# A change to a kernel

A Trainium2 kernel in raw Bass. Each change is traced through the code before it is run; then its result is given, and at the end why.

## The inputs

From the reference program:

~~~python
kernel_name = 'mk_metaformer_d1_conv_nhwc768_r2_ca2980'
~~~

The reference program's inputs, by name, type and shape:

~~~text
x: float32 [1, 48, 48, 384]
L0_conv_qkv_w: float32 [384, 1152]
L0_conv_qkv_b: float32 [1152]
L0_conv_proj_w: float32 [384, 384]
L0_conv_proj_b: float32 [384]
L0_conv_rel_pos_h: float32 [95, 32]
L0_conv_rel_pos_w: float32 [95, 32]
L0_ffn_Wg: float32 [384, 8]
L0_ffn_bg: float32 [8]
L0_ffn_W1: float32 [8, 384, 1536]
L0_ffn_b1: float32 [8, 1536]
L0_ffn_W2: float32 [8, 1536, 384]
L0_ffn_b2: float32 [8, 384]
~~~

## The kernel

This version passes the check below. Parts that the changes do not touch are left out, as marked.

~~~python
from contextlib import ExitStack
import concourse.bass as bass
from concourse import mybir
F32 = mybir.dt.float32
F32R = mybir.dt.float32r
ACT = mybir.ActivationFunctionType
ALU = mybir.AluOpType
AX = mybir.AxisListType
P = 128
SIDE = 48
S = SIDE * SIDE
C = 384
KC = C // P
HEADS = 12
HD = C // HEADS
TILES = S // P
TB = 384
# ... lines 18 to 26 left out
def phase_qkv(nc, x, qkv_w, qkv_b, qkv_b_t, qk_hi_d, qk_lo_d, v_d):
    GT = 6
    with ExitStack() as ctx:
        def sb(name, shape, dt=F32):
            return ctx.enter_context(nc.sbuf_tensor(name, shape, dt))
        def sem(name):
            return ctx.enter_context(nc.semaphore(name))
# ... lines 34 to 52 left out
        v_sb = sb("v_sb", [P, HEADS, TILES, VW], F32R)
# ... lines 54 to 71 left out
        lo_ok = sem("lo_ok")
# ... lines 73 to 81 left out
        def _(sp):
# ... lines 83 to 88 left out
            with sp.Fori(0, BLOCKS // 2) as i:
                for par in range(2):
                    blk = 2 * i + par
                    sp.wait_ge(hi_ok, OPB * blk + QK_TILES)
                    sp.wait_ge(lo_ok, OPB * blk + QK_TILES)
# ... lines 94 to 98 left out
            sp.wait_ge(lo_ok, OPB * BLOCKS)
            for h in range(HEADS):
# ... lines 101 to 103 left out
            sp.wait_ge(v_out, 16 * HEADS)
        @block.gpsimd
        def _(pool):
            for par in range(2):
                pool.sem_inc(st_out[par], 32)
# ... lines 109 to 114 left out
        def _(act):
# ... lines 116 to 120 left out
            with act.Fori(0, BLOCKS // 2) as i:
# ... lines 122 to 135 left out
        def _(dve):
            dve.sem_inc(vf_ok, TPB)
# ... lines 138 to 146 left out
            for g in range(TILES // GT):
# ... lines 148 to 162 left out
                if g == 0:
                    dve.wait_ge(w_hi_ok, 1)
                    dve.tensor_tensor(w_lo[:], w_raw[:], w_hi[:].bitcast(F32), ALU.subtract).then_inc(w_lo_ok, 1)
            with dve.Fori(0, BLOCKS // 2) as i:
                for par in range(2):
                    blk = 2 * i + par
                    for t in range(TPB):
                        tile = bass.ds(TPB * blk + t, 1)
                        last = dve.tensor_scalar(xn[par][:, t, :], x_sb[:, tile, :].rearrange("p a c -> p (a c)"),
                                                 mv[:, tile, 0:1].rearrange("p a c -> p (a c)"), rstd[:, tile],
                                                 ALU.subtract, ALU.mult)
                    last.then_inc(xn_ok, 1)
                    dve.wait_ge(xt_hi_ok, blk + 1)
                    dve.tensor_tensor(xt_lo[par][:], ps_t[:, :, 0:TB], xt_hi[par][:].bitcast(F32),
                                      ALU.subtract).then_inc(xt_lo_ok, 1)
                    for m in range(QK_TILES):
                        dve.wait_ge(hi_ok, OPB * blk + m + 1)
                        dve.scalar_tensor_tensor(qk_lo[par][:, m, :], ps_y[:, m % 3, 0:TB], b_qk[:, m:m + 1],
                                                 qk_hi[par][:, m, :].bitcast(F32), ALU.add, ALU.subtract).then_inc(lo_ok, 1)
# ... lines 182 to 184 left out
                    for t in range(TPB):
                        dve.wait_ge(hi_ok, OPB * blk + QK_TILES + t + 1)
                        tile = bass.ds(TPB * blk + t, 1)
                        dve.tensor_tensor(v_sb[:, :, tile, HD:2 * HD],
                                          v_f[:, t, :].rearrange("p (h a d) -> p h a d", a=1, d=HD),
                                          v_sb[:, :, tile, 0:HD].bitcast(F32), ALU.subtract).then_inc(lo_ok, 1)
        @block.tensor
        def _(pe):
            pe.wait_ge(ident_ok, 2)
            pe.wait_ge(w_lo_ok, 1)
            with pe.Fori(0, BLOCKS // 2) as i:
                for par in range(2):
# ... lines 197 to 205 left out
                    for m in range(QK_TILES):
                        if m < 3:
                            pe.wait_ge(vf_ok, TPB * blk + m + 1)
                        else:
                            pe.wait_ge(lo_ok, OPB * blk + m - 2)
# ... lines 211 to 216 left out
                    for t in range(TPB):
                        pe.wait_ge(lo_ok, OPB * blk + t + 4)
# ... lines 219 to 224 left out
def phase_rel(nc, rel_t, qk_hi_d, qk_lo_d, rel_hi_d, rel_lo_d):
    with ExitStack() as ctx:
        def sb(name, shape, dt=F32):
            return ctx.enter_context(nc.sbuf_tensor(name, shape, dt))
        def sem(name):
            return ctx.enter_context(nc.semaphore(name))
# ... lines 231 to 235 left out
        GROUPS = HEADS // HPT
# ... lines 237 to 255 left out
        def _(sp):
            for r in range(3):
                sp.dma_start(tab_raw[r * HD:(r + 1) * HD, :, :], rel_t.rearrange("a d n -> d a n")).then_inc(tab_in, 16)
            with sp.Fori(0, GROUPS) as g:
# ... lines 260 to 268 left out
                        sp.dma_start(d[bass.ds(g * HPT, HPT), a * SIDE:(a + 1) * SIDE, :].rearrange("h r n -> r h n"),
                                     o[a][:].bitcast(F32)).then_inc(r_out[a], 16)
            for a in range(2):
                sp.wait_ge(r_out[a], 32 + 32 * GROUPS)
        @block.gpsimd
        def _(pool):
            for a in range(2):
                pool.sem_inc(r_out[a], 32)
            pool.sem_inc(ps_ok, 1)
            pool.memset(neg_lo[:], 0.0).then_inc(mask_ok, 1)
            pool.wait_ge(mask_ok, 1)
            pool.memset(neg_lo[HD:2 * HD, :], -1.0).then_inc(mask_ok, 1)
        @block.tensor
        def _(pe):
            pe.wait_ge(tab_ok, 1)
            with pe.Fori(0, GROUPS) as g:
                pe.wait_ge(q_in, 48 * g + 48)
                for f in range(FILLS):
                    a, bank = f // (FILLS // 2), f % BANKS
                    pe.wait_ge(r_lo, FILLS * g + f + 1)
                    for n in range(CPB):
                        c = (f * CPB + n) % SIDE
                        own = slice(c, S, SIDE) if a == 0 else slice(c * SIDE, (c + 1) * SIDE)
                        last = pe.matmul(ps[0:SIDE, bank, n * NQ:(n + 1) * NQ],
                                         tab[:, a, SIDE - 1 - c:REL - c], q_sb[:, :, own], start=True, stop=True)
                    last.then_inc(ps_ok, 1)
        def places(o, f):
            c = f * CPB % SIDE
            v = o[:].rearrange("r h (y x) -> r h y x", x=SIDE)
            if f < FILLS // 2:
                return v[:, :, :, c:c + CPB].rearrange("r h y c -> r c h y")
            return v[:, :, c:c + CPB, :].rearrange("r h c x -> r c h x")
        def results(bank):
            return ps[0:SIDE, bank, 0:CPB * NQ].rearrange("r (c h y) -> r c h y", c=CPB, h=HPT)
        @block.scalar
        def _(act):
            act.wait_ge(tab_in, 48)
            act.copy(tab_hi[:], tab_raw[:]).then_inc(tab_hi_ok, 1)
            with act.Fori(0, GROUPS) as g:
                for f in range(FILLS):
                    a = f // (FILLS // 2)
                    if f % (FILLS // 2) == 0:
                        act.wait_ge(r_out[a], 32 * g + 32)
                    act.wait_ge(ps_ok, FILLS * g + f + 2)
                    act.copy(places(out_hi[a], f), results(f % BANKS)).then_inc(r_hi, 1)
        @block.vector
        def _(dve):
            dve.sem_inc(r_lo, BANKS)
            dve.wait_ge(mask_ok, 2)
            dve.wait_ge(tab_hi_ok, 1)
            dve.scalar_tensor_tensor(tab[:], tab_hi[:].bitcast(F32), neg_lo[0:K3, :], tab_raw[:], ALU.mult, ALU.add).then_inc(tab_ok, 1)
            with dve.Fori(0, GROUPS) as g:
                for f in range(FILLS):
                    a = f // (FILLS // 2)
                    dve.wait_ge(r_hi, FILLS * g + f + 1)
                    dve.tensor_tensor(places(out_lo[a], f), results(f % BANKS), places(out_hi[a], f).bitcast(F32),
                                      ALU.subtract).then_inc(r_lo, 1)
QB = 2 * TB
QBLOCKS = S // QB
VARIANTS = TILES // 3
# ... lines 329 to 335 stand in the diff
    with ExitStack() as ctx:
        def sb(name, shape, dt=F32):
            return ctx.enter_context(nc.sbuf_tensor(name, shape, dt))
        def sem(name):
            return ctx.enter_context(nc.semaphore(name))
        query_hi = [sb(f"query_hi{i}", [P, S], F32R) for i in range(2)]
        key_hi = [sb(f"key_hi{i}", [P, S], F32R) for i in range(2)]
        query_rest = [sb(f"query_rest{i}", [TOP, VARIANTS, QB], F32R) for i in range(QBLOCKS)]
        key_rest = [sb(f"key_rest{i}", [TOP, S], F32R) for i in range(2)]
        val = [sb(f"val{i}", [P, TILES, VW], F32R) for i in range(2)]
        p_hi = [sb(f"p_hi{i}", [P, 2, TB], F32R) for i in range(RING)]
        p_lo = [sb(f"p_lo{i}", [P, 2, TB], F32R) for i in range(RING)]
        p_f = [sb(f"p_f{i}", [P, 2, TB]) for i in range(2)]
        hot_hi = sb("hot_hi", [P, S])
        hot_rest = sb("hot_rest", [P, S])
        ident = sb("ident2", [P, P])
        mx = [sb(f"mx{i}", [P, 6, 3]) for i in range(QBLOCKS)]
        neg_m = [sb(f"neg_m{i}", [P, 6]) for i in range(QBLOCKS)]
        neg_mt = [sb(f"neg_mt{i}", [6, P], F32R) for i in range(QBLOCKS)]
        o_t = [sb(f"o_t{i}", [VW, 2, TB]) for i in range(2)]
        ps_s = ctx.enter_context(nc.psum_tensor("ps_s", [P, 4, 512], F32))
        ps_m = ctx.enter_context(nc.psum_tensor("ps_m", [P, 2, 512], F32))
        ps_o = ctx.enter_context(nc.psum_tensor("ps_o", [P, 2, 512], F32))
        hot_ok = sem("hot_ok")
        hot_hi_ok = sem("hot_hi_ok")
        hot_rest_ok = sem("hot_rest_ok")
        hi_in = [sem(f"hi_in{i}") for i in range(2)]
        kv_in = [sem(f"kv_in{i}") for i in range(2)]
        rest_in = [sem(f"rest_in{i}") for i in range(QBLOCKS)]
        m_out = sem("m_out")
# ... lines 366 to 372 stand in the diff
        neg_ok = sem("neg_ok")
        turned = sem("turned2")
        negt_ok = sem("negt_ok")
        acc_a = sem("acc_a")
        acc_d = sem("acc_d")
        ot_out = [sem(f"ot_out{i}") for i in range(2)]
        block = ctx.enter_context(nc.Block())
        loop_heads = HEADS - 2
        def chunk_at(h, par, k):
# ... lines 382 to 387 stand in the diff
            return None if b is None or (last and b < 2) else b
        @block.sync
        def _(sp):
            def load_hi(h, par):
                rows = bass.ds(h * HD, HD)
                krows = bass.ds(C + h * HD, HD)
                sp.dma_start(key_hi[par][0:HD, :].bitcast(F32), qk_hi_d[krows, :]).then_inc(hi_in[par], 16)
                sp.dma_start(query_hi[par][0:HD, :].bitcast(F32), qk_hi_d[rows, :]).then_inc(hi_in[par], 16)
                sp.dma_start(query_hi[par][HD:P, :].bitcast(F32), rel_hi_d[bass.ds(h, 1), :, :].rearrange("a r n -> (a r) n")).then_inc(hi_in[par], 16)
            def load_kv(h, par):
                krows = bass.ds(C + h * HD, HD)
                sp.dma_start(key_rest[par][0:HD, :].bitcast(F32), qk_hi_d[krows, :]).then_inc(kv_in[par], 16)
                sp.dma_start(key_rest[par][HD:2 * HD, :].bitcast(F32), qk_lo_d[krows, :]).then_inc(kv_in[par], 16)
                sp.dma_start(val[par][:].bitcast(F32).rearrange("p t w -> p (t w)"), v_d[bass.ds(h, 1), :, :].rearrange("a p n -> (a p) n")).then_inc(kv_in[par], 16)
            def load_rest(h, b):
                rows = bass.ds(h * HD, HD)
                dst = query_rest[b]
                cols = slice(b * QB, (b + 1) * QB)
                def shared(src):
                    return src.rearrange("r (a n) -> r a n", a=1).broadcast_to([src.shape[0], VARIANTS, QB])
                rel = rel_lo_d[bass.ds(h, 1), :, cols].rearrange("a r n -> (a r) n")
                sp.dma_start(dst[0:HD, :, :].bitcast(F32), shared(qk_lo_d[rows, cols])).then_inc(rest_in[b], 16)
                sp.dma_start(dst[HD:2 * HD, :, :].bitcast(F32), shared(qk_hi_d[rows, cols])).then_inc(rest_in[b], 16)
                sp.dma_start(dst[2 * HD:2 * HD + SIDE, :, :].bitcast(F32), shared(rel[0:SIDE, :])).then_inc(rest_in[b], 16)
                sp.dma_start(dst[2 * HD + SIDE:TOP - 1, :, :].bitcast(F32),
                             rel[SIDE:2 * SIDE, :].rearrange("(v r) n -> r v n", r=VROWS)).then_inc(rest_in[b], 16)
            def load_max(h, b):
                row = m_d[bass.ds(h, 1), b * QB:(b + 1) * QB]
                sp.wait_ge(negt_ok, QBLOCKS * h + b + 1)
                sp.dma_start(row.rearrange("a (t p) -> (a t) p", p=P), neg_mt[b][:].bitcast(F32)).then_inc(m_out, 16)
                sp.wait_ge(m_out, 16 * (QBLOCKS * h + b + 1))
                sp.dma_start(query_rest[b][TOP - 1:TOP, :, :].bitcast(F32),
                             row.rearrange("r (a n) -> r a n", a=1).broadcast_to([1, VARIANTS, QB])).then_inc(rest_in[b], 16)
            def store(h, par, b):
                g = (QBLOCKS * par + b) % 2
                sp.wait_ge(acc_a, QBLOCKS * h + b + 2)
                sp.wait_ge(acc_d, QBLOCKS * h + b + 2)
                sp.dma_start(ot_d[bass.ds(h, 1), :, b * QB:(b + 1) * QB].rearrange("a r n -> (a r) n"),
                             o_t[g][:].rearrange("r c n -> r (c n)")).then_inc(ot_out[g], 16)
            def head(h, par, last=False):
                if not last:
                    sp.wait_ge(s_ok, UNITS * h + LEAD)
                    load_hi(h + 1, 1 - par)
                load_max(h, 2)
                if not last:
                    sp.wait_ge(pv_ok, UNITS * h + RING)
                    load_kv(h + 1, 1 - par)
                for b in range(QBLOCKS):
                    if not last:
                        sp.wait_ge(s_ok, UNITS * h + TILES * (b + 1))
                        load_rest(h + 1, b)
                    store(h, par, b)
                    if not last and b < 2:
                        load_max(h + 1, b)
            sp.wait_ge(hot_hi_ok, 2)
            load_hi(0, 0)
            sp.wait_ge(hot_rest_ok, 2)
            load_kv(0, 0)
            for b in range(QBLOCKS):
                load_rest(0, b)
            for b in range(2):
                load_max(0, b)
            with sp.Fori(0, loop_heads // 2) as i:
                for par in range(2):
                    head(2 * i + par, par)
            head(HEADS - 2, 0)
            head(HEADS - 1, 1, last=True)
            for g in range(2):
                sp.wait_ge(ot_out[g], 16 + 16 * QBLOCKS * HEADS // 2)
        @block.gpsimd
        def _(pool):
            for g in range(2):
                pool.sem_inc(ot_out[g], 16)
            n = 0
            def made(ins):
                nonlocal n
                n += 1
                ins.then_inc(hot_ok, 1)
                pool.wait_ge(hot_ok, n)
            def fill_where(m, base, pattern):
                view = m[:].rearrange("p (y x) -> p y x", x=SIDE) if len(pattern) == 2 else m[:].rearrange("p (v y x) -> p v y x", y=VROWS, x=SIDE)
                made(pool.affine_select(out=view, in_=view, compare_op=ALU.not_equal, fill=1.0, base=base,
                                        pattern=pattern, channel_multiplier=1))
            made(pool.memset(hot_hi[:], 0.0))
            fill_where(hot_hi, -HD, [[0, SIDE], [-1, SIDE]])
            fill_where(hot_hi, -(HD + SIDE), [[-1, SIDE], [0, SIDE]])
            made(pool.memset(hot_rest[:], 0.0))
            fill_where(hot_rest, -2 * HD, [[0, SIDE], [-1, SIDE]])
            fill_where(hot_rest, -(2 * HD + SIDE), [[0, VARIANTS], [-1, VROWS], [0, SIDE]])
            fill_where(hot_rest, -(TOP - 1), [[0, SIDE], [0, SIDE]])
# ... lines 478 to 483 stand in the diff
                tile = slice(s // 3 * P, (s // 3 + 1) * P)
                for c in range(2):
                    keys = slice(s % 3 * QB + c * TB, s % 3 * QB + (c + 1) * TB)
                    last = pe.matmul(ps[:, c, 0:TB], query_hi[tp][:, tile], key_hi[tp][:, keys], start=True, stop=True)
                last.then_inc(mm_ok, 1)
            def scores(n, par, idx, turn=None):
                b, j = idx // TILES, idx % TILES
                bank = 2 * (idx % 2)
                pe.wait_ge(f_ok, n + 1)
                if turn is not None:
                    pe.transpose(ps_s[0:6, bank, TB:TB + P], neg_m[turn][:], ident[:])
                for c in range(2):
                    pe.matmul(ps_s[:, bank + c, 0:TB], key_hi[par][:, j * P:(j + 1) * P],
                              query_hi[par][:, b * QB + c * TB:b * QB + (c + 1) * TB], start=True, stop=False)
                for c in range(2):
# ... lines 499 to 507 stand in the diff
                                         start=(j == 0 and part is p_hi), stop=(j == TILES - 1 and part is p_lo))
                last.then_inc(pv_ok, 1)
            def head(h, par, last=False):
                for k in range(UNITS):
                    up, idx = unit_at(par, k)
                    if not (last and up != par):
                        turn = turned_at(k, last)
                        if idx == 0:
                            pe.wait_ge(kv_in[up], 48 * ((h + 1) // 2 + 1) if isinstance(h, int) else 48 * (h0 + 1 + par))
                        if idx % TILES == 0:
                            pe.wait_ge(rest_in[idx // TILES], 80 * (h + 1 + (up != par)))
                        if turn is not None:
                            pe.wait_ge(neg_ok, QBLOCKS * (h + (turn < 2)) + turn + 1)
                        scores(UNITS * h + k + LEAD, up, idx, turn)
                    tp, s = chunk_at(h, par, k)
                    if not (last and tp != par):
                        if s == 0:
                            pe.wait_ge(hi_in[tp], 48 * ((h + 1) // 2 + 1) if isinstance(h, int) else 48 * (h0 + 1 + par))
                        pe.wait_ge(mx_ok, UNITS * (h + 1) + k - SHIFT)
                        chunk(tp, s, ps_m)
# ... lines 528 to 534 stand in the diff
                if s >= 3:
                    pe.wait_ge(mx_ok, s - 2)
                chunk(0, s, spare[s % 3])
                for b in range(2):
                    if s == TILES * (b + 1) + 3:
                        if b == 0:
                            pe.wait_ge(hot_ok, 9)
                        pe.wait_ge(neg_ok, b + 1)
                        pe.transpose(ps_o[0:6, b, 0:P], neg_m[b][:], ident[:]).then_inc(turned, 1)
            pe.wait_ge(mx_ok, UNITS - SHIFT)
            pe.wait_ge(kv_in[0], 48)
            pe.wait_ge(rest_in[0], 80)
            for idx in range(LEAD):
                scores(idx, 0, idx)
            pe.wait_ge(negt_ok, 2)
            with pe.Fori(0, loop_heads // 2) as h0:
                for par in range(2):
                    head(2 * h0 + par, par)
            head(HEADS - 2, 0)
# ... lines 554 to 573 stand in the diff
                        act.wait_ge(pv_ok, UNITS * h + k + 1 + RING)
                        act.wait_ge(ot_out[g], out_count(h, par, b))
                        act.copy(o_t[g][:, 0, :], ps_o[0:VW, 0, 0:TB]).then_inc(acc_a, 1)
            def out_count(h, par, b):
                return 16 * ((QBLOCKS * par + b) // 2) + 16 * QBLOCKS * half(h, par) + 16
            def half(h, par):
                return (h - par) // 2 if isinstance(h, int) else h0
            act.wait_ge(hot_ok, 3)
            for i in range(2):
                act.copy(key_hi[i][:], hot_hi[:]).then_inc(hot_hi_ok, 1)
            act.sem_inc(acc_a, 1)
            act.sem_inc(f_ok, 2)
            for b in range(2):
# ... lines 587 to 593 stand in the diff
            head(HEADS - 2, 0)
            head(HEADS - 1, 1, last=True)
        @block.vector
        def _(dve):
            def reduce(count, s, ps):
                dve.wait_ge(mm_ok, count + 1)
                dve.tensor_reduce(mx[s // TILES][:, s // 3 % 6, s % 3:s % 3 + 1], ps[:, :, 0:TB], AX.XY, ALU.max).then_inc(mx_ok, 1)
# ... lines 601 to 618 stand in the diff
                        dve.wait_ge(pv_ok, UNITS * h + k + 1 + RING)
                        dve.wait_ge(ot_out[g], out_count(h, par, b))
                        dve.tensor_copy(o_t[g][:, 1, :], ps_o[0:VW, 1, 0:TB]).then_inc(acc_d, 1)
            def out_count(h, par, b):
                return 16 * ((QBLOCKS * par + b) // 2) + 16 * QBLOCKS * half(h, par) + 16
# ... lines 624 to 630 stand in the diff
                dve.tensor_copy(key_rest[i][:], hot_rest[0:TOP, :]).then_inc(hot_rest_ok, 1)
# ... lines 632 to 638 stand in the diff
            head(HEADS - 2, 0)
            head(HEADS - 1, 1, last=True)
EXPERTS = 8
TOP_K = 2
FF = 4 * C
QUARTERS = 4
FQ = FF // QUARTERS
FC = FQ // P
def phase_proj(nc, x, ot_d, proj_w, proj_b, gate_w, gate_b, x1, xt_hi, xt_lo, comb):
    with ExitStack() as ctx:
        def sb(name, shape, dt=F32):
            return ctx.enter_context(nc.sbuf_tensor(name, shape, dt))
        def sem(name):
            return ctx.enter_context(nc.semaphore(name))
        oh = sb("oh", [P, KC, S])
        ol = sb("ol", [P, KC, S])
        rsum = sb("rsum", [HEADS, S])
        spread = sb("spread", [HEADS, KC, P])
        o_f = [sb(f"o_f{i}", [P, KC, TB]) for i in range(2)]
        o_hi = [sb(f"o_hi{i}", [P, KC, TB], F32R) for i in range(2)]
        o_lo = [sb(f"o_lo{i}", [P, KC, TB], F32R) for i in range(2)]
        w_raw = sb("pw_raw", [P, KC, C])
        w_hi = sb("pw_hi", [P, KC, C], F32R)
        w_lo = sb("pw_lo", [P, KC, C], F32R)
        g_raw = sb("g_raw", [P, KC, EXPERTS])
        g_hi = sb("g_hi", [P, KC, EXPERTS], F32R)
        g_lo = sb("g_lo", [P, KC, EXPERTS], F32R)
        g_b = sb("g_b", [EXPERTS, 1])
        p_b = sb("p_b", [P, C])
        ident = sb("ident3", [P, P])
        stats = sb("stats2", [P, TILES, 6])
        mv = sb("mv2", [P, TILES, 2])
        veps = sb("veps2", [P, TILES])
        root = sb("root2", [P, TILES])
        rstd = sb("rstd2", [P, TILES])
        nt = sb("nt2", [P, TILES])
        xn = [sb(f"xnn{i}", [P, TPB, C]) for i in range(2)]
        logit_t = rsum[0:EXPERTS, :]
        gate = sb("gate", [P, TILES, EXPERTS])
        gate_e = sb("gate_e", [P, TILES, EXPERTS])
        beats = sb("beats", [P, EXPERTS, TILES, EXPERTS])
        rank = sb("rank", [P, TILES, EXPERTS])
        top = sb("top", [P, TILES])
        ps_r = ctx.enter_context(nc.psum_tensor("ps_r", [P, KC, 512], F32))
        ps_y = ctx.enter_context(nc.psum_tensor("ps_y2", [P, TPB, 512], F32))
        ps_g = ctx.enter_context(nc.psum_tensor("ps_g", [P, 2, 512], F32))
        ps_t = [ps_r, ps_y]
        o_in = sem("o_in")
        x_in = sem("x_in2")
        w_in = sem("w_in2")
        const_ok = sem("const_ok")
        w_hi_ok = sem("w_hi_ok2")
        w_lo_ok = sem("w_lo_ok2")
        x_ok = sem("x_ok")
        o_sum = sem("o_sum")
        r_ok = sem("r_ok")
        spread_ok = sem("spread_ok")
        of_ok = sem("of_ok")
        ohi_ok = sem("ohi_ok")
# ... lines 698 to 714 left out
        def _(sp):
# ... lines 716 to 723 left out
            sp.wait_ge(o_in, 16 * (2 * HEADS + 1))
        @block.gpsimd
        def _(pool):
# ... lines 727 to 737 left out
            pool.wait_ge(o_in, 16 * (2 * HEADS + 1))
            with pool.Fori(0, BLOCKS) as b:
# ... lines 740 to 742 left out
        def _(pe):
# ... lines 744 to 751 left out
            with pe.Fori(0, BLOCKS // 2) as i:
# ... lines 753 to 769 left out
            with pe.Fori(0, BLOCKS // 2) as i:
# ... lines 771 to 773 left out
                for par in range(2):
# ... lines 775 to 778 left out
                    for n, (w, v) in enumerate([(g_hi, xt_hi), (g_lo, xt_hi), (g_hi, xt_lo)]):
# ... lines 780 to 789 left out
        def _(act):
# ... lines 791 to 798 left out
            with act.Fori(0, BLOCKS // 2) as i:
# ... lines 800 to 805 left out
            with act.Fori(0, BLOCKS // 2) as i:
# ... lines 807 to 816 left out
        def _(dve):
# ... lines 818 to 822 left out
            dve.sem_inc(x1_ok, TPB)
            dve.sem_inc(of_ok, 1)
            dve.sem_inc(lt_ok, 2)
# ... lines 826 to 830 left out
            dve.tensor_tensor(w_lo[:], w_raw[:], w_hi[:].bitcast(F32), ALU.subtract).then_inc(w_lo_ok, 1)
            dve.tensor_tensor(g_lo[:], g_raw[:], g_hi[:].bitcast(F32), ALU.subtract).then_inc(w_lo_ok, 1)
            dve.wait_ge(o_in, 16 * (2 * HEADS + 1))
# ... lines 834 to 840 left out
            with dve.Fori(0, BLOCKS // 2) as i:
                for par in range(2):
                    normalised(i, par)
                for par in range(2):
                    dve.wait_ge(ohi_ok, 2 * i + par + 1)
                    dve.tensor_tensor(o_lo[par][:], o_f[par][:], o_hi[par][:].bitcast(F32), ALU.subtract).then_inc(olo_ok, 1)
# ... lines 847 to 867 left out
            with dve.Fori(0, BLOCKS // 2) as i:
                for par in range(2):
                    blk = 2 * i + par
                    for t in range(TPB):
                        tile = bass.ds(TPB * blk + t, 1)
                        last = dve.tensor_scalar(xn[par][:, t, :], x1[:, tile, :].rearrange("p a c -> p (a c)"),
                                                 mv[:, tile, 0:1].rearrange("p a c -> p (a c)"), rstd[:, tile],
                                                 ALU.subtract, ALU.mult)
                    last.then_inc(xn_ok, 1)
                for par in range(2):
# ... lines 878 to 880 left out
                    dve.tensor_tensor(xt_lo[:, :, cols], ps_t[par][:, :, 0:TB], xt_hi[:, :, cols].bitcast(F32),
                                      ALU.subtract).then_inc(tlo_ok, 1)
# ... lines 883 to 888 left out
            dve.tensor_tensor(gate[:], logits, over(top[:]), ALU.subtract).then_inc(e_in, 1)
# ... lines 890 to 902 left out
def phase_experts(nc, w1_u, b1_t, w2_u, b2, out, x1, xt_hi, xt_lo, comb):
    with ExitStack() as ctx:
        def sb(name, shape, dt=F32):
            return ctx.enter_context(nc.sbuf_tensor(name, shape, dt))
        def sem(name):
            return ctx.enter_context(nc.semaphore(name))
        WN = KC * FQ
        w1_raw = [sb(f"w1_raw{i}", [P, KC, FQ]) for i in range(2)]
        w2_raw = [sb(f"w2_raw{i}", [P, FC, C]) for i in range(2)]
        w1_hi = [sb(f"w1_hi{i}", [P, KC, FQ], F32R) for i in range(2)]
        w1_lo = [sb(f"w1_lo{i}", [P, KC, FQ], F32R) for i in range(2)]
        w2_hi = [sb(f"w2_hi{i}", [P, FC, C], F32R) for i in range(2)]
        w2_lo = [sb(f"w2_lo{i}", [P, FC, C], F32R) for i in range(2)]
        h_f = sb("h_f", [P, FC, TB])
        h_hi = [sb(f"h_hi{i}", [P, FC, TB], F32R) for i in range(2)]
        h_lo = [sb(f"h_lo{i}", [P, FC, TB], F32R) for i in range(2)]
        b1_sb = sb("b1_sb", [P, EXPERTS * FF // P])
        b2_sb = sb("b2_sb", [P, EXPERTS * C])
        ps_h = ctx.enter_context(nc.psum_tensor("ps_h", [P, FC, 512], F32))
# ... lines 922 to 929 left out
        g_f = sem("g_f_ok")
        g_lo = sem("g_lo_ok")
# ... lines 932 to 936 left out
        UNITS_E = EXPERTS * QUARTERS
        CB2 = C // QUARTERS
        OUT_CREDIT = TILES + 1
        @block.sync
        def _(sp):
            sp.dma_start(b1_sb[:], b1_t).then_inc(b_in, 16)
            sp.dma_start(b2_sb[:], b2.rearrange("(a e) n -> a (e n)", a=1).broadcast_to([P, EXPERTS * C])).then_inc(b_in, 16)
            with sp.Fori(0, UNITS_E // 2) as i:
                for par in range(2):
                    u = 2 * i + par
                    sp.wait_ge(w_ok, u + 1)
                    sp.dma_start(w1_raw[par][:].rearrange("p k n -> p (k n)"), w1_u[bass.ds(u, 1), :, :].rearrange("a p n -> (a p) n")).then_inc(raw_in[par], 16)
                    sp.dma_start(w2_raw[par][:].rearrange("p k n -> p (k n)"), w2_u[bass.ds(u, 1), :, :].rearrange("a p n -> (a p) n")).then_inc(raw_in[par], 16)
            sp.wait_ge(y_free, TPB + UNITS_E * TILES)
            sp.wait_ge(b2_ok, UNITS_E * TILES)
            sp.dma_start(out.rearrange("(t p) c -> p t c", p=P), x1[:]).then_inc(done, 16)
            sp.wait_ge(done, 16)
        @block.gpsimd
        def _(pool):
            pool.sem_inc(w_ok, 2)
            with pool.Fori(0, UNITS_E // 2) as i:
                for par in range(2):
                    u = 2 * i + par
                    pool.wait_ge(raw_in[par], 32 * i + 32)
                    pool.wait_ge(y_ok, TILES * u - TILES + OUT_CREDIT)
                    pool.sem_inc(split_go, 1)
                    pool.tensor_copy(w1_hi[par][:], w1_raw[par][:]).then_inc(w_hi_ok, 1)
                    pool.tensor_copy(w2_hi[par][:], w2_raw[par][:]).then_inc(w_hi_ok, 1)
                    pool.wait_ge(w_hi_ok, 4 * i + 2 * par + 2)
                    pool.tensor_tensor(w1_lo[par][:], w1_raw[par][:], w1_hi[par][:].bitcast(F32), ALU.subtract)
                    pool.tensor_tensor(w2_lo[par][:], w2_raw[par][:], w2_hi[par][:].bitcast(F32), ALU.subtract).then_inc(w_ok, 1)
        @block.tensor
        def _(pe):
            with pe.Fori(0, UNITS_E // 2) as i:
                for w in range(2):
                    with pe.Fori(0, BLOCKS // 2) as j:
                        pe.wait_ge(w_ok, 2 * i + w + 3)
                        for par in range(2):
                            blk = 2 * j + par
                            n = (2 * i + w) * BLOCKS + blk
                            cols = bass.ds(blk * TB, TB)
                            for f in range(FC):
                                pe.wait_ge(g_f, FC * n + f + 1)
                                cut = slice(f * P, (f + 1) * P)
                                for m, (wt, v) in enumerate([(w1_hi, xt_hi), (w1_lo, xt_hi), (w1_hi, xt_lo)]):
                                    for k in range(KC):
                                        last = pe.matmul(ps_h[:, f, 0:TB], wt[w][:, k, cut], v[:, k, cols],
                                                         start=(m + k == 0), stop=(m == 2 and k == KC - 1))
                                last.then_inc(h_ok, 1)
                            for f in range(FC):
                                pe.wait_ge(g_lo, FC * n + f + 1 + FC)
                                for t in range(TPB):
                                    if f == 0:
                                        pe.wait_ge(y_free, TPB * n + t + 1)
                                    cut = slice(t * P, (t + 1) * P)
                                    for m, (v, wt) in enumerate([(h_hi, w2_hi), (h_hi, w2_lo), (h_lo, w2_hi)]):
                                        last = pe.matmul(ps_o[:, t, 0:C], v[par][:, f, cut], wt[w][:, f, :],
                                                         start=(m + f == 0), stop=(m == 2 and f == FC - 1))
                                    if f == FC - 1:
# ... lines 996 to 1003 stand in the diff
                        n = u * BLOCKS + 2 * j + par
                        act.wait_ge(y_ok, TPB * n - TPB + OUT_CREDIT)
                        for f in range(FC):
                            bias = b1_sb[:, bass.ds(FC * u + f, 1)]
                            act.wait_ge(h_ok, FC * n + f + 1)
                            act.activation(h_hi[par][:, f, :], ps_h[:, f, 0:TB], ACT.Gelu, bias=bias).then_inc(g_hi, 1)
                            act.wait_ge(g_lo, FC * n + f + 1)
                            act.activation(h_f[:, f, :], ps_h[:, f, 0:TB], ACT.Gelu, bias=bias).then_inc(g_f, 1)
        @block.vector
        def _(dve):
            dve.sem_inc(g_lo, FC)
            dve.sem_inc(y_ok, OUT_CREDIT)
            dve.sem_inc(y_free, TPB)
            dve.wait_ge(b_in, 32)
            with dve.Fori(0, EXPERTS) as e:
                with dve.Fori(0, QUARTERS) as q:
                    with dve.Fori(0, BLOCKS // 2) as j:
# ... lines 1021 to 1035 stand in the diff
                                weight = comb[:].rearrange("p e t -> p (e t)")[:, bass.ds(e * TILES + TPB * blk + t, 1)]
                                dve.wait_ge(y_ok, TPB * n + t + 1 + OUT_CREDIT)
                                dve.scalar_tensor_tensor(row, ps_o[:, t, 0:C], weight, row, ALU.mult, ALU.add).then_inc(y_free, 1)
def program(nc, x, qkv_w, qkv_b, qkv_b_t, proj_w, proj_b, rel_t, gate_w, gate_b, w1_u, b1_t, w2_u, b2, out):
    def dram(name, shape):
        return nc.dram_tensor(name, shape, F32).ap()
    nc.disable_value_cache = True
    qk_hi_d = dram("qk_hi_d", [2 * C, S])
    qk_lo_d = dram("qk_lo_d", [2 * C, S])
    v_d = dram("v_d", [HEADS, P, TILES * VW])
    rel_hi_d = dram("rel_hi_d", [HEADS, 2 * SIDE, S])
    rel_lo_d = dram("rel_lo_d", [HEADS, 2 * SIDE, S])
    m_d = dram("m_d", [HEADS, S])
    ot_d = dram("ot_d", [HEADS, VW, S])
    phase_qkv(nc, x, qkv_w, qkv_b, qkv_b_t, qk_hi_d, qk_lo_d, v_d)
    phase_rel(nc, rel_t, qk_hi_d, qk_lo_d, rel_hi_d, rel_lo_d)
    phase_attention(nc, qk_hi_d, qk_lo_d, rel_hi_d, rel_lo_d, v_d, m_d, ot_d)
    with ExitStack() as ctx:
        x1 = ctx.enter_context(nc.sbuf_tensor("x1", [P, TILES, C], F32))
        xt_hi = ctx.enter_context(nc.sbuf_tensor("xt_hi", [P, KC, S], F32R))
        xt_lo = ctx.enter_context(nc.sbuf_tensor("xt_lo", [P, KC, S], F32R))
        comb = ctx.enter_context(nc.sbuf_tensor("comb", [P, EXPERTS, TILES], F32))
        phase_proj(nc, x, ot_d, proj_w, proj_b, gate_w, gate_b, x1, xt_hi, xt_lo, comb)
        phase_experts(nc, w1_u, b1_t, w2_u, b2, out, x1, xt_hi, xt_lo, comb)
def kernel(**inputs):
    import numpy as np
    import concourse.bacc as bacc
    from concourse.bass_utils import run_bass_kernel_spmd
    a = {k: np.asarray(v) for k, v in inputs.items()}
    laid = {
        "x": a["x"].reshape(S, C),
        "qkv_w": a["L0_conv_qkv_w"],
        "qkv_b": a["L0_conv_qkv_b"],
        "qkv_b_t": a["L0_conv_qkv_b"].reshape(-1, P).T,
        "proj_w": a["L0_conv_proj_w"],
        "proj_b": a["L0_conv_proj_b"],
        "rel_t": np.stack([a["L0_conv_rel_pos_w"][::-1].T, a["L0_conv_rel_pos_h"][::-1].T]),
        "gate_w": a["L0_ffn_Wg"],
        "gate_b": a["L0_ffn_bg"],
        "w1_u": a["L0_ffn_W1"].reshape(EXPERTS, KC, P, QUARTERS, FQ).transpose(0, 3, 2, 1, 4).reshape(-1, P, KC * FQ),
        "b1_t": a["L0_ffn_b1"].reshape(-1, P).T,
        "w2_u": a["L0_ffn_W2"].reshape(EXPERTS * QUARTERS, FC, P, C).transpose(0, 2, 1, 3).reshape(-1, P, FC * C),
        "b2": a["L0_ffn_b2"],
    }
    laid = {k: np.ascontiguousarray(v) for k, v in laid.items()}
    nc = bacc.Bacc("TRN2", target_bir_lowering=False, num_devices=1)
    aps = {k: nc.dram_tensor(k, v.shape, mybir.dt.from_np(v.dtype), kind="ExternalInput").ap() for k, v in laid.items()}
    out = nc.dram_tensor("out", (S, C), F32, kind="ExternalOutput").ap()
    program(nc, **aps, out=out)
    r = run_bass_kernel_spmd(nc, [laid], core_ids=[0])
    return r.results[0]["out"].reshape(a["x"].shape)
~~~

## The check

Each version is built for the chip and then run in the instruction-level simulator with its race detector on. The run must end, and the outputs must be finite and agree with the reference within bounds. A version can fail by a data race, a semaphore race, a deadlock, NaN or inf, wrong values, a read of memory that it has not written, or a refusal by the build. The simulator fills memory that was never written with NaN and refuses most reads of bytes that still belong to an earlier tile.

## Change 1, to the kernel above

~~~diff
--- before.py
+++ after.py
@@ -329,7 +329,8 @@
 VROWS = SIDE // VARIANTS
 TOP = 2 * HD + SIDE + VROWS + 1
 UNITS = QBLOCKS * TILES
-LEAD = 2
+LEAD = 3
+POOL_EVERY = 6
 SHIFT = 4
 RING = 4
 def phase_attention(nc, qk_hi_d, qk_lo_d, rel_hi_d, rel_lo_d, v_d, m_d, ot_d):
@@ -366,7 +367,8 @@
         s_ok = sem("s_ok")
         hi_ok = sem("p_hi_ok")
         f_ok = sem("f_ok")
-        lo_ok = sem("p_lo_ok")
+        lo_dve = sem("p_lo_dve")
+        lo_pool = sem("p_lo_pool")
         pv_ok = sem("pv_ok")
         mm_ok = sem("mm_ok")
         mx_ok = sem("mx_ok")
@@ -382,6 +384,15 @@
             return (par, UNITS - SHIFT + k) if k < SHIFT else (1 - par, k - SHIFT)
         def unit_at(par, k):
             return (par, k + LEAD) if k + LEAD < UNITS else (1 - par, k + LEAD - UNITS)
+        def lo_done(h, idx):
+            if idx % POOL_EVERY == POOL_EVERY - 1:
+                return lo_pool, UNITS // POOL_EVERY * h + idx // POOL_EVERY + 1
+            return lo_dve, (UNITS - UNITS // POOL_EVERY) * h + idx - idx // POOL_EVERY + 1
+        def low(engine, n, par, idx):
+            r = (2 * par + idx) % RING
+            engine.wait_ge(f_ok, n + 3)
+            engine.tensor_tensor(p_lo[r][:], p_f[idx % 2][:], p_hi[r][:].bitcast(F32),
+                                 ALU.subtract).then_inc(lo_done(0, idx)[0], 1)
         turn_at = {TILES + SHIFT + 2: 0, 2 * TILES + SHIFT + 2: 1, SHIFT + 2: 2}
         def turned_at(k, last):
             b = turn_at.get(k)
@@ -478,6 +489,12 @@
             made(pool.memset(ident[:], 0.0))
             made(pool.affine_select(out=ident[:], in_=ident[:], compare_op=ALU.not_equal, fill=1.0, base=0,
                                     pattern=[[-1, P]], channel_multiplier=1))
+            def head(h, par):
+                for idx in range(POOL_EVERY - 1, UNITS, POOL_EVERY):
+                    low(pool, UNITS * h + idx, par, idx)
+            with pool.Fori(0, HEADS // 2) as h0:
+                for par in range(2):
+                    head(2 * h0 + par, par)
         @block.tensor
         def _(pe):
             def chunk(tp, s, ps):
@@ -499,9 +516,9 @@
                     last = pe.matmul(ps_s[:, bank + c, 0:TB], key_rest[par][:, j * P:(j + 1) * P],
                                      query_rest[b][:, j // 3, c * TB:(c + 1) * TB], start=False, stop=True)
                 last.then_inc(s_ok, 1)
-            def pv(n, par, idx):
+            def pv(h, par, idx):
                 j, r = idx % TILES, (2 * par + idx) % RING
-                pe.wait_ge(lo_ok, n + 3)
+                pe.wait_ge(*lo_done(h, idx))
                 for part in (p_hi, p_lo):
                     for c in range(2):
                         last = pe.matmul(ps_o[0:VW, c, 0:TB], val[par][:, j, :], part[r][:, c, :],
@@ -528,7 +545,7 @@
                     if k % TILES == 0:
                         pe.wait_ge(acc_a, QBLOCKS * h + k // TILES + 1)
                         pe.wait_ge(acc_d, QBLOCKS * h + k // TILES + 1)
-                    pv(UNITS * h + k, par, k)
+                    pv(h, par, k)
             pe.wait_ge(hi_in[0], 48)
             spare = [ps_m, ps_s[:, 0:2, :], ps_s[:, 2:4, :]]
             for s in range(UNITS - SHIFT):
@@ -554,20 +571,22 @@
             head(HEADS - 1, 1, last=True)
         @block.scalar
         def _(act):
-            def exps(n, par, idx, turn=None):
+            def exps(h, par, idx, turn=None):
+                n = UNITS * h + idx
                 bank, r = 2 * (idx % 2), (2 * par + idx) % RING
                 act.wait_ge(s_ok, n + 1)
                 act.wait_ge(pv_ok, n + 1)
                 act.activation(p_hi[r][:], ps_s[:, bank:bank + 2, 0:TB], ACT.Exp).then_inc(hi_ok, 1)
                 if turn is not None:
                     act.copy(neg_mt[turn][:], ps_s[0:6, bank, TB:TB + P]).then_inc(negt_ok, 1)
-                act.wait_ge(lo_ok, n + 1)
+                if not (isinstance(h, int) and UNITS * h + idx < 2):
+                    act.wait_ge(*(lo_done(h, idx - 2) if idx >= 2 else lo_done(h - 1, idx - 2 + UNITS)))
                 act.activation(p_f[idx % 2][:], ps_s[:, bank:bank + 2, 0:TB], ACT.Exp).then_inc(f_ok, 1)
             def head(h, par, last=False):
                 for k in range(UNITS):
                     up, idx = unit_at(par, k)
                     if not (last and up != par):
-                        exps(UNITS * h + k + LEAD, up, idx, turned_at(k, last))
+                        exps(h + (up != par), up, idx, turned_at(k, last))
                     if k % TILES == TILES - 1:
                         b = k // TILES
                         g = (QBLOCKS * par + b) % 2
@@ -587,7 +606,7 @@
                 act.wait_ge(turned, b + 1)
                 act.copy(neg_mt[b][:], ps_o[0:6, b, 0:P]).then_inc(negt_ok, 1)
             for idx in range(LEAD):
-                exps(idx, 0, idx)
+                exps(0, 0, idx)
             with act.Fori(0, loop_heads // 2) as h0:
                 for par in range(2):
                     head(2 * h0 + par, par)
@@ -601,18 +620,14 @@
                 if s % TILES == TILES - 1:
                     dve.wait_ge(mx_ok, count + 1)
                     dve.tensor_reduce(neg_m[s // TILES][:], mx[s // TILES][:], AX.X, ALU.max, negate=True).then_inc(neg_ok, 1)
-            def low(n, par, idx):
-                r = (2 * par + idx) % RING
-                dve.wait_ge(f_ok, n + 3)
-                dve.tensor_tensor(p_lo[r][:], p_f[idx % 2][:], p_hi[r][:].bitcast(F32), ALU.subtract).then_inc(lo_ok, 1)
             def head(h, par, last=False):
                 for k in range(UNITS):
                     tp, s = chunk_at(h, par, k)
                     if not (last and tp != par):
                         reduce(UNITS * (h + 1) + k - SHIFT, s, ps_m)
                     up, idx = unit_at(par, k)
-                    if not (last and up != par):
-                        low(UNITS * h + k + LEAD, up, idx)
+                    if not (last and up != par) and idx % POOL_EVERY < POOL_EVERY - 1:
+                        low(dve, UNITS * h + k + LEAD, up, idx)
                     if k % TILES == TILES - 1:
                         b = k // TILES
                         g = (QBLOCKS * par + b) % 2
@@ -624,7 +639,6 @@
             def half(h, par):
                 return (h - par) // 2 if isinstance(h, int) else h0
             dve.sem_inc(acc_d, 1)
-            dve.sem_inc(lo_ok, 2)
             dve.sem_inc(pv_ok, RING)
             dve.wait_ge(hot_ok, 7)
             for i in range(2):
@@ -632,7 +646,8 @@
             for s in range(UNITS - SHIFT):
                 reduce(s, s, [ps_m, ps_s[:, 0:2, :], ps_s[:, 2:4, :]][s % 3])
             for idx in range(LEAD):
-                low(idx, 0, idx)
+                if idx % POOL_EVERY < POOL_EVERY - 1:
+                    low(dve, idx, 0, idx)
             with dve.Fori(0, loop_heads // 2) as h0:
                 for par in range(2):
                     head(2 * h0 + par, par)
@@ -996,8 +1011,8 @@
                                         last.then_inc(y_ok, 1)
         @block.scalar
         def _(act):
-            act.sem_inc(g_f, FC)
             act.wait_ge(b_in, 32)
+            act.activation(h_f[:, 0, 0:1], b1_sb[:, 0:1], ACT.Gelu).then_inc(g_f, FC)
             with act.Fori(0, UNITS_E) as u:
                 with act.Fori(0, BLOCKS // 2) as j:
                     for par in range(2):
@@ -1021,15 +1036,15 @@
                         for par in range(2):
                             blk = 2 * j + par
                             n = e * (QUARTERS * BLOCKS) + q * BLOCKS + blk
+                            for f in range(FC):
+                                dve.wait_ge(g_f, FC * n + f + 1 + FC)
+                                dve.tensor_tensor(h_lo[par][:, f, :], h_f[:, f, :], h_hi[par][:, f, :].bitcast(F32),
+                                                  ALU.subtract).then_inc(g_lo, 1)
                             for t in range(TPB):
                                 part = x1[:, bass.ds(TPB * blk + t, 1), bass.ds(q * CB2, CB2)].rearrange("p a c -> p (a c)")
                                 weight = comb[:].rearrange("p e t -> p (e t)")[:, bass.ds(e * TILES + TPB * blk + t, 1)]
                                 dve.scalar_tensor_tensor(part, b2_sb[:, bass.ds(e * C + q * CB2, CB2)], weight, part,
                                                          ALU.mult, ALU.add).then_inc(b2_ok, 1)
-                            for f in range(FC):
-                                dve.wait_ge(g_f, FC * n + f + 1 + FC)
-                                dve.tensor_tensor(h_lo[par][:, f, :], h_f[:, f, :], h_hi[par][:, f, :].bitcast(F32),
-                                                  ALU.subtract).then_inc(g_lo, 1)
                             dve.wait_ge(b2_ok, TPB * n + TPB)
                             for t in range(TPB):
                                 row = x1[:, bass.ds(TPB * blk + t, 1), :].rearrange("p a c -> p (a c)")
~~~

### Trace

1. Hunks in order.
 - Constants: `LEAD` 2→3, `POOL_EVERY = 6`.
 - Semaphores: `lo_ok` splits into `lo_dve` and `lo_pool`.
 - Helpers: `lo_done` and a shared `low` touch `p_lo[r]`, `p_f[idx % 2]`, `p_hi[r]`.
 - Pool: a new loop runs `low` for idx 5, 11, ..., 53.
 - PE: `pv` takes h and waits on `lo_done`.
 - ACT: `exps` takes h; its `p_f` wait uses `lo_done` two units back.
 - DVE: `low` skips idx % 6 == 5; `sem_inc(lo_ok, 2)` goes.
 - Experts ACT: `sem_inc(g_f, FC)` becomes a Gelu into `h_f[:, 0, 0:1]` incrementing by FC.
 - Experts DVE: the `h_lo` loop moves ahead of the `b2` loop.

2. Constants: TILES = 18, QBLOCKS = 3, UNITS = 54, RING = 4. FQ = 384, so FC = 3; TPB is taken as TB / P = 3.

3. Do the counts in `lo_done` match the increments? Pool idx 5 of head 0 gives 0 + 0 + 1 = 1, idx 53 gives 8 + 1 = 9, and idx 5 of head 1 gives 9 + 1 = 10. DVE idx 0 gives 1, idx 4 gives 5, idx 6 gives 6 - 1 + 1 = 6, idx 52 gives 52 - 8 + 1 = 45, and idx 0 of head 1 gives 46. Each engine takes its own units in order, so every value names exactly one unit. Each semaphore has one incrementing engine, so no mixed increments can meet a wait. The starting credit of 2 is gone and no formula counts it. No printed attention line still names `lo_ok`.

4. Buffer `p_f[idx % 2]`: can ACT overwrite it while Pool reads? For unit 7, ACT waits `lo_done(h, 5)` = `lo_pool` ≥ 9h + 1. For idx 0 and 1 of the next head it waits `lo_done(h - 1, 52)` on DVE and `lo_done(h - 1, 53)` on Pool, where `exps` received `h + (up != par)`; the head named is thus the one just finishing. Units 0 and 1 of head 0 skip the wait because nothing was read before. UNITS is even, so parity carries over heads. The overwrite is ordered on whichever engine did the read.

5. Buffers `p_lo[r]` and `p_hi[r]`: r = (2 * par + idx) % 4, and 54 % 4 = 2, so the ring continues across heads. ACT waits `pv_ok, n + 1` with four credits, hence pv(n - 4) is complete. Pool and DVE write `p_lo` after `engine.wait_ge(f_ok, n + 3)`; `f_ok` starts at 2, so unit n's second exponential is done, which carries the PE order. `pv` waits its own unit's `lo_done`, whose `low` also read `p_hi`. A Pool write after an earlier DVE write of one slot, unit 5 after unit 1, is ordered DVE → PE → ACT → Pool.

6. Pool legality: both inputs and the output are SBUF, with `p_hi` bitcast to F32 and an F32R result, so the Trainium skill's rule that GpSimd cannot touch PSUM is not met. Successive Pool units share no written slot unguarded, and 6 trips × 2 parities × 9 give 108 increments, the count for 12 heads. Pool enters the loop only after both `ident` fills.

7. Is LEAD = 3 too deep for two `ps_s` slots? `scores(n)` waits `f_ok` ≥ n + 1, so exps(n - 2) has read its banks. Prologue: scores(0) and scores(1) pass on credits, and scores(2) needs f_ok = 3, given by exps(0), which has four `pv_ok` credits and no low wait. exps(2) waits `lo_dve` ≥ 1; DVE's prologue does low(0) after its 50 reductions, and PE already needed those. No cycle at the start.

8. Middle trip, PE k = 17: scores(20) needs exps(18), which needs pv(14) and low(16). The chunk needs the reduction of DVE trip 16, preceded there by low(18) in trip 15. pv(17) needs Pool's low(17), which needs exps(17) only. ACT at k = 17 does exps(20), needing pv(16) and low(18), and only then waits for pv(17). DVE at k = 17 does low(20) and then the same wait. PE reaches pv(17) without either copy; only pv(18) needs them. The ring of four just holds the lead of three: exps(k + 3) needs pv(k - 1).

9. Head boundary: at k = 51 PE issues idx 0 of the next head after `kv_in` and `rest_in[0]`. SP issues `load_kv` after pv(54h - 1), and `load_max(h + 1, 0)` after the store of block 0 and `negt_ok`, fed by the turn at k = 24. Turn 0 needs chunk 17, reduced at k = 21. idx 36 at k = 33 needs `load_max(h, 2)`, fed by the turn at k = 6. SP reaches it after `s_ok` ≥ 54h + 3, whose last score is issued at k = 53 of the previous head. All precede their consumer. In the last head `last and up != par` skips k = 51..53 on PE, ACT and DVE alike, and Pool's idx 53 is issued by PE at k = 50.

10. Do `load_hi` and `load_rest` still spare what scores read? `s_ok` ≥ 54h + 3 covers unit 54h - 1, the last user of the other parity. `s_ok` ≥ 54h + 18(b + 1) covers block b. The transpose region `TB:TB + P` ends at 512 and is copied by ACT before that unit's `f_ok`. Closed.

11. Experts Gelu: it reads `b1_sb` after `b_in` ≥ 32, which both loads supply. Does its one-column write to `h_f` race with the later full write by ACT? PE's first matmul waits `g_f` ≥ 1, which exists only after this Gelu completes; ACT then waits `h_ok` ≥ 1 before touching `h_f`. The first DVE read waits `g_f` ≥ 4. The chain is explicit. The increment is 3 rather than 1; the Trainium skill's short list says compute semaphores go by 1, without naming a refusal for more. This leaves a small build risk.

12. Experts DVE order: h_lo of block n waits `g_f` ≥ 3n + f + 4, coming from ACT after `y_ok` for blocks up to n - 2. None of that needs this block's `b2` add. PE's `y_free` ≥ 3n + t + 1 is met by block n - 1's rows, done earlier on DVE. The `b2` add to `x1` still precedes `dve.wait_ge(b2_ok, TPB * n + TPB)` and the row update. Does the add follow an older row write of the same tile, six blocks back? Block n - 1's `y_ok` wait already covers `y_free` of block n - 2, through PE. Sums reorder nothing within one element.

13. Weighing: no cycle, unordered access or miscount was found. The riskiest new access is Pool's read of `p_f[1]` beside ACT's refill, closed by `act.wait_ge(*(lo_done(h, idx - 2) ...))`. The remaining doubt is the increment by FC on an activation. The forecast is a pass.

Verdict before the run: it passes the check (chance of passing: 88 in 100).

### Result

The version passed the check.

## Why change 1 passed

A near version deadlocked:

~~~text
DeadlockException: Deadlock detected!
simulate(): machine quiescent with 16 timeline(s) still parked — deadlock:
  Core 0: ACT waits for PE, PE waits for ACT.
  The program has branches, so an instruction said to be still to come may never run.
  Core 0: ACT is stuck at I-9217 (EventSemaphore, just before kernel.py:579): s_ok (Sem144) is 3 and must be >= 56. PE I-3951 (Matmult, kernel.py:516) would add 1, but comes 3 instructions after I-3948, where PE is stuck; 212 more instructions would add to it.
[cut]
~~~

From that version to this one:

~~~diff
--- before.py
+++ after.py
@@ -607,5 +607,5 @@
                 act.copy(neg_mt[b][:], ps_o[0:6, b, 0:P]).then_inc(negt_ok, 1)
             for idx in range(LEAD):
-                exps(idx, 0, idx)
+                exps(0, 0, idx)
             with act.Fori(0, loop_heads // 2) as h0:
                 for par in range(2):
~~~

The easiest place to break is the changed meaning of the first argument of `exps`. It was a global unit number; now `def exps(h, par, idx, turn=None)` forms `n = UNITS * h + idx`, so every caller must pass a head.

The prologue line `exps(0, 0, idx)` does so: n = 0, 1, 2, and ACT waits for `s_ok` ≥ 1, 2, 3. Unit 2 takes its `p_f` wait from `lo_done(0, 0)`, that is `lo_dve` ≥ 1.

The near version kept `exps(idx, 0, idx)`. At idx = 1 that gives n = 54 + 1 = 55 and a wait for `s_ok` ≥ 56, the number in the message. `s_ok` stands at 3 because PE issued units 0 and 1 on the two `f_ok` credits, and unit 2 after ACT's first `exps`. PE is then likely at unit 3, whose `pe.wait_ge(f_ok, n + 1)` needs 4, the increment that unit 1's `exps` would give. The parked I-3948 lies three instructions before I-3951, and a `scores` call without a turn has four matmuls. ACT and PE wait on each other.

The rule comes from the code and the message: a wait's target must count the increments that can precede it.

The trace in hindsight. The forecast was right. Step 7 decided it: its "scores(2) needs f_ok = 3, given by exps(0)" recounts correctly, and step 8's pv(14), pv(16) and low(18) also hold.

The gap is that step 7 took unit numbers for the prologue without quoting the edited call `exps(0, 0, idx)`, and step 4 checked only the loop's `h + (up != par)`. The near version broke at exactly that unquoted call.

Step 2's TPB = 3 was assumed from lines not printed. The pass settles step 11's doubt for the build and simulator: an increment by FC = 3 on an activation was accepted. It settles nothing about the chip (not run there).

To carry over. When a helper's parameter changes meaning, such as from a unit number to a head, recompute the wait target at every call site for its first two trips, prologue calls included; trip 0 can hide a stale argument.
